# A change to a kernel

A Trainium2 kernel in raw Bass. Each change is traced through the code before it is run; then its result is given, and at the end why.

## The inputs

From the reference program:

~~~python
kernel_name = 'mk_sandwich_d1_jaxref_r8_1efdc5'
~~~

The reference program's inputs, by name, type and shape:

~~~text
L0_attn_in_sequence_bwc: float32 [2, 2048, 128]
L0_attn_projection_1nck: float32 [1, 16, 128, 8]
L0_attn_halves: float32 [16, 28]
L0_attn_diagonals_nk: float32 [16, 8]
L0_attn_mixer_w: float32 [128, 128]
L0_attn_mixer_b: float32 [128]
L0_ffn_gate_w: float32 [8, 128]
L0_ffn_beta: float32 [8]
L0_ffn_gate_proj_w: float32 [8, 128, 256]
L0_ffn_up_proj_w: float32 [8, 128, 256]
L0_ffn_down_proj_w: float32 [8, 256, 128]
L0_ffn_shared_gate_w: float32 [1, 128, 256]
L0_ffn_shared_up_w: float32 [1, 128, 256]
L0_ffn_shared_down_w: float32 [1, 256, 128]
~~~

## The kernel

This version passes the check below. Parts that the changes do not touch are left out, as marked.

~~~python
from contextlib import ExitStack
import concourse.bass as bass
from concourse import mybir
F32 = mybir.dt.float32
F32R = mybir.dt.float32r
BF16 = mybir.dt.bfloat16
I32 = mybir.dt.int32
U32 = mybir.dt.uint32
ALU = mybir.AluOpType
ACT = mybir.ActivationFunctionType
AX = mybir.AxisListType
P = 128
G = 4
EPS = 1e-5
TOPK = 2
def build_sandwich(nc, x, proj, halves, diag, mixer_w, mixer_b, gate_w, beta,
                   wg, wu, wd, sg, su, sd, out):
    B, W, C = x.shape
    H, K = diag.shape
    E, _, M = wg.shape
    MC = M // P
    TPB = W // P
    QS = TPB // G
    STEPS = B * QS
    TILES = B * TPB
    T = B * W
    assert C == P and H * K == P and B == 2 and TOPK * M == 4 * P and STEPS == E
    REGION = T + P
    ROW = P + 4
    EMPTY_REGION = E * REGION
    UNROLL = 12
    SLOTS = -(-((TOPK * T + E * (P - 1)) // P) // UNROLL) * UNROLL
    NOWHERE = TOPK * T
    SRC = 4
    SENT = 16 * G * TOPK
    x_v = x.rearrange("b (p j) c -> p b j c", p=P)
    out_v = out.rearrange("b (p j) c -> p b j c", p=P)
    with ExitStack() as ctx:
        def sb(name, shape, dt=F32):
            return ctx.enter_context(nc.sbuf_tensor(name, shape, dt))
        def sem(name):
            return ctx.enter_context(nc.semaphore(name))
# ... lines 43 to 45 left out
        X = sb("X", [P, B, TPB, C])
        xnT = sb("xnT", [P, B, TPB * P])
        x1 = sb("x1", [P, B, TPB, C])
        ysh = sb("ysh", [P, B, TPB, C])
        ids = sb("ids", [P, TOPK, B, TPB], I32)
        gu_f = sb("gu_f", [P, E + 1, 2 * M])
        gu_hi = sb("gu_hi", [P, E, 2 * M], F32R)
# ... lines 53 to 58 stand in the diff
        ones_b = sb("ones_b", [P, P], BF16)
        iota8 = sb("iota8", [P, E])
        centre = sb("centre", [P, P])
        ones_row = sb("ones_row", [1, P])
        ones_r = sb("ones_r", [1, P], F32R)
# ... lines 64 to 66 left out
        upto = sb("upto", [1, E, E])
        regbase = sb("regbase", [P, E])
        mhalf = sb("mhalf", [P, 2, G])
        table_in = sb("table_in", [P, G])
        empty_row = sb("empty_row", [P, ROW])
        Wc = sb("Wc", [P, H, K])
        WT = sb("WT", [P, P])
        mix = sb("mix", [P, C])
        mixT = sb("mixT", [P, C])
        mixb = sb("mixb", [P, 1])
        ucomp = sb("ucomp", [P, K])
        dcomp = sb("dcomp", [P, 1])
# ... lines 79 to 82 left out
        LT = sb("LT", [P, P])
        gw = sb("gw", [E, C])
        gwT = sb("gwT", [P, E])
        beta_bc = sb("beta_bc", [P, E])
        S_sb = [sb(f"S_sb{b}", [P, P]) for b in range(B)]
        T1 = [sb(f"T1_{b}", [P, P]) for b in range(B)]
        Gm = [sb(f"Gm{b}", [P, P]) for b in range(B)]
        R_sb = [sb(f"R_sb{b}", [P, P]) for b in range(B)]
        A_sb = [sb(f"A_sb{b}", [P, P]) for b in range(B)]
# ... lines 92 to 95 left out
        rstd1 = sb("rstd1", [P, STEPS, G])
        shift1 = sb("shift1", [P, STEPS, G])
        sumsq = [sb(f"sumsq{u}", [P, G]) for u in range(2)]
        vpe = [sb(f"vpe_{u}", [P, 2, G]) for u in range(2)]
        rstd = [sb(f"rstd_{u}", [P, 2, G]) for u in range(2)]
        st3 = [sb(f"st3_{u}", [P, G, 6]) for u in range(2)]
        mv3 = [sb(f"mv3_{u}", [P, G, 2]) for u in range(2)]
        src = [sb(f"src{u}", [P, TOPK, G, ROW]) for u in range(SRC)]
# ... lines 104 to 111 stand in the diff
        chosen = sb("chosen", [P, G, TOPK, E])
        picked = sb("picked", [P, G, TOPK, E])
        mask = sb("mask", [P, G + 1, E], BF16)
# ... lines 115 to 118 left out
        pad_row = sb("pad_row", [1, E], I32)
        cnt = sb("cnt", [1, E])
        cnti = sb("cnti", [1, E], I32)
        ntiles_i = sb("ntiles_i", [1, E], I32)
        ntiles = sb("ntiles", [1, E])
# ... lines 124 to 131 stand in the diff
        row_g = sb("row_g", [1, SLOTS])
        row_i = sb("row_i", [1, SLOTS], I32)
        rowt = [sb(f"rowt{v}", [P, ROW]) for v in range(UNROLL)]
# ... lines 135 to 143 left out
        first_y = X
        second_y = xnT[:].rearrange("p b (t c) -> p b t c", c=C)
        bank = [ctx.enter_context(nc.psum_tensor(f"bank{i}", [P, 512], F32)) for i in range(8)]
        xnT_ps = bank[4:6]
        S_ps = [bank[6 + b][:, 0:P] for b in range(B)]
        chain_ps = [bank[6 + b][:, P:2 * P] for b in range(B)]
        LT_ps = bank[2][:, 0:P]
        gwT_ps = bank[3][:, 2 * P:2 * P + E]
        WT_ps = bank[3][:, 0:P]
# ... lines 153 to 158 stand in the diff
        lg_ps = bank[3][:, 0:G * E].rearrange("p (i e) -> p i e", i=G)
        pre_ps = bank[3][:, 128:128 + (G + 1) * E].rearrange("p (i e) -> p i e", i=G + 1)
        gate_ps = [bank[4], bank[6]]
        up_ps = [bank[5], bank[7]]
        rowT_ps = bank[0:2]
# ... lines 164 to 167 left out
        x_in = [sem(f"x_in{n}") for n in range(STEPS)]
        attn_w_in = sem("attn_w_in")
        metric_in = sem("metric_in")
        router_w_in = sem("router_w_in")
        shared_in = sem("shared_in")
        gu_in = sem("gu_in")
# ... lines 174 to 179 stand in the diff
        prep_sb = sem("prep_sb")
        bias_ready = sem("bias_ready")
        metric_ready = sem("metric_ready")
# ... lines 183 to 189 left out
        xn_done = sem("xn_done")
        gram_tr = sem("gram_tr")
        gram_done = sem("gram_done")
        xnT_done = sem("xnT_done")
        chain_mm = [sem(f"chain_mm{b}") for b in range(B)]
        chain_sb = [sem(f"chain_sb{b}") for b in range(B)]
# ... lines 196 to 202 stand in the diff
        vpe3_done = sem("vpe3_done")
        xt_done = sem("xt_done")
        xT_tr = sem("xT_tr")
# ... lines 206 to 219 left out
        hid_done = sem("hid_done")
        ysh_mm = sem("ysh_mm")
        ysh_done = sem("ysh_done")
        down_c = sem("down_c")
# ... lines 224 to 253 left out
        def after(eng, s, value):
            if not isinstance(value, int) or value > 0:
                eng.wait_ge(s, value)
# ... lines 257 to 268 left out
        def tiles(t, s):
            return t[:, s // QS, s % QS * G:(s % QS + 1) * G]
        def tile(t, s, i):
            return t[:, s // QS, s % QS * G + i, :]
        def bc(ap, axis, shape):
# ... lines 274 to 289 stand in the diff
            sp.dma_start(gu_f[:, 0:E, 0:M], wg.rearrange("e h m -> h e m")).then_inc(gu_in, 16)
            sp.dma_start(gu_f[:, 0:E, M:2 * M], wu.rearrange("e h m -> h e m")).then_inc(gu_in, 16)
            for e in range(E):
                sp.dma_start(down[:, e, :, :], wd[e].rearrange("(a p) h -> p a h", p=P)).then_inc(down_in, 16)
            sp.wait_ge(route_consts, 1)
            sp.dma_start(rows_d[EMPTY_REGION:EMPTY_REGION + P, :], empty_row[:]).then_inc(empty_out, 16)
            pad_at = [sp.alloc_register(f"pad_at{e}") for e in range(E)]
            sp.wait_ge(pad_ready, 1)
            sp.reg_load(pad_at, pad_row[0:1, 0:E])
            for e in range(E):
                row = sp.snap(pad_at[e], min_val=0, max_val=EMPTY_REGION)
                sp.dma_start(rows_d[bass.ds(row, P), :], empty_row[:]).then_inc(pads_out, 16)
            sp.wait_ge(tables, 1)
            for u in range(SRC):
                sp.wait_ge(rows_out[u], SENT * STEPS // SRC)
            sp.wait_ge(empty_out, 16)
            sp.wait_ge(pads_out, 16 * E)
# ... lines 307 to 327 left out
        def _(gp):
            done = [0]
            def link(ins):
                done[0] += 1
                ins.then_inc(pool_chain, 1)
                gp.wait_ge(pool_chain, done[0])
# ... lines 334 to 336 left out
            link(nc.gpsimd.affine_select(out=ident[:], in_=ident[:], compare_op=ALU.not_equal, fill=1.0,
                                         base=0, pattern=[[-1, P]], channel_multiplier=1))
# ... lines 339 to 341 left out
            link(nc.gpsimd.affine_select(out=headmask[:], in_=headmask[:], compare_op=ALU.is_ge, fill=0.0,
                                         base=0, pattern=[[-K, H], [0, K]], channel_multiplier=1))
            link(nc.gpsimd.affine_select(out=headmask[:], in_=headmask[:], compare_op=ALU.is_ge, fill=0.0,
                                         base=K - 1, pattern=[[K, H], [0, K]], channel_multiplier=-1))
# ... lines 346 to 357 left out
            def ln1(s):
                gp.wait_ge(mv1_done, s + 1)
                nc.gpsimd.tensor_scalar(nmean1[:, s, :], mv1[:, s, :, 0], -1.0, None, ALU.mult)
                gp.wait_ge(vpe1_done, s + 1)
                link(nc.gpsimd.tensor_tensor(rstd1[:, s, :], vpe1[:, s, :], mhalf[:, 0, :], ALU.pow))
                nc.gpsimd.tensor_tensor(shift1[:, s, :], nmean1[:, s, :], rstd1[:, s, :],
                                        ALU.mult).then_inc(ln1_done, 1)
            for s in range(QS):
                ln1(s)
            gp.wait_ge(metric_in, 16 * K)
            nc.gpsimd.tensor_tensor(ubig[:].rearrange("p (h k) -> p h k", h=H),
                                    bc(ucomp[:], 1, [P, H, K]), headmask[:], ALU.mult).then_inc(metric_ready, 1)
# ... lines 370 to 407 stand in the diff
            def store(j, v):
                gp.wait_ge(eo_done, j * UNROLL + v + 1)
                gp.sem_inc(waits_apart, 1)
# ... lines 411 to 415 left out
            for n, (s, at, count) in enumerate(units):
                u = n % 2
                after(gp, sum_done, n - 1)
                gp.wait_ge(sumsq4_done, n + 1)
                nc.gpsimd.tensor_scalar(vpe[u][:, 1, 0:count], sumsq[u][:, 0:count], 1.0 / P, EPS, ALU.mult,
                                        ALU.add).then_inc(ln4_c, 1)
                gp.wait_ge(ln4_c, 2 * n + 1)
                nc.gpsimd.tensor_tensor(rstd[u][:, 1, 0:count], vpe[u][:, 1, 0:count], mhalf[:, 0, 0:count],
# ... lines 424 to 452 stand in the diff
                nc.scalar.activation(S_sb[b][:], S_ps[b], ACT.Copy).then_inc(chain_sb[b], 1)
            def chain_copy(b, n, dst):
                act.wait_ge(chain_mm[b], n)
                nc.scalar.activation(dst[b][:], chain_ps[b], ACT.Copy).then_inc(chain_sb[b], 1)
            def LT_copy():
                act.wait_ge(LT_mm, 1)
                nc.scalar.activation(LT[:], LT_ps, ACT.Copy).then_inc(LT_sb, 1)
            def squares(i):
                act.wait_ge(attn_mm, i + 1)
                after(act, vpe2_done, i - 1)
                for n in range(G):
                    last = nc.scalar.activation(junk[i % 2][:, n, :], attn_ps[i][:, n * P:(n + 1) * P], ACT.Square,
                                                accum_out=sumsq[i % 2][:, n:n + 1])
                last.then_inc(sumsq_done, 1)
            def xT_copy(i):
                act.wait_ge(xT_tr, i + 1)
                after(act, gu_mm, (i - 1) * MC)
                nc.scalar.activation(xT[i % 2][:], xT_ps[:, :], ACT.Copy).then_inc(xT_sb, 1)
            def tanh(i):
                act.wait_ge(lgb_done, i + 1)
                after(act, prob_c, (i - 1) * 2)
                nc.scalar.activation(th[i % 2][:], lg_ps, ACT.Tanh, scale=0.5).then_inc(th_done, 1)
            def second_rows(i):
                act.wait_ge(xt_done, (i + 1) * G)
                nc.scalar.activation(src[i % SRC][:, 1, :, 0:P], src[i % SRC][:, 0, :, 0:P],
                                     ACT.Copy).then_inc(src_x_done, 1)
            def silu(i, a):
                act.wait_ge(gu_mm, i * MC + a + 1)
                after(act, hid_done, (i - 1) * MC + a + 1)
                nc.scalar.activation(silT[a][:], gate_ps[a][:, :], ACT.Silu).then_inc(silu_done, 1)
            def ysh_copy(i):
                act.wait_ge(ysh_mm, i + 1)
                nc.scalar.activation(tiles(ysh, i).rearrange("p i c -> p (i c)"), ysh_ps[:, :],
                                     ACT.Copy).then_inc(ysh_done, 1)
            def high(e):
                nc.scalar.activation(gu_hi[:, e, :], gu_f[:, e, :], ACT.Copy).then_inc(gu_hi_done, 1)
            def centre_down(e, n):
                for a in range(MC):
                    last = nc.scalar.activation(down_junk[:, a, :], down[:, e, a, :], ACT.Copy, scale=-1.0 / C,
                                                accum_out=down_nmean[:, e, a:a + 1])
                last.then_inc(down_c, 1)
                act.wait_ge(down_c, 2 * n + 1)
                for a in range(MC):
# ... lines 496 to 544 stand in the diff
                after(act, slot_mm, r - 3)
                nc.scalar.activation(rh[v % 4][:], rowT_ps[v % 2][:, 0:P], ACT.Copy).then_inc(rh_done, 1)
            def routed(j, v):
                r = j * UNROLL + v
                if not isinstance(r, int) or r < SLOTS:
# ... lines 550 to 554 left out
                if not isinstance(r, int) or 1 <= r <= SLOTS:
# ... lines 556 to 558 left out
                    nc.scalar.activation(hidT[w].rearrange("p a t -> p (a t)"), hidT_ps[w],
                                         ACT.Copy).then_inc(hidT_done, 1)
# ... lines 561 to 576 left out
        def _(dve):
            def stats1(s):
                dve.wait_ge(x_in[s], 16)
                for i in range(G):
                    nc.vector.bn_stats(st1[s % 2][:, i, :], tile(X, s, i)).then_inc(st1_w, 1)
                for i in range(G):
                    dve.wait_ge(st1_w, s * G + i + 1)
                    last = nc.vector.bn_aggr(mv1[:, s, i, :], st1[s % 2][:, i, :])
                last.then_inc(mv1_done, 1)
                dve.wait_ge(mv1_done, s + 1)
                nc.vector.tensor_scalar(vpe1[:, s, :], mv1[:, s, :, 1], EPS, None, ALU.add).then_inc(vpe1_done, 1)
            def xnT_copy(s):
                dve.wait_ge(gram_tr, s + 1)
                nc.vector.tensor_copy(xnT[:, s // QS, s % QS * G * P:(s % QS + 1) * G * P],
                                      xnT_ps[s % 2][:, :]).then_inc(xnT_done, 1)
            def head_blocks(b):
# ... lines 593 to 604 stand in the diff
            nc.vector.tensor_tensor(metric[:], ubigT_ps, udiag[:], ALU.add).then_inc(metric_ready, 1)
            xnT_copy(3)
            dve.wait_ge(bias_ready, 1)
# ... lines 608 to 622 stand in the diff
                        scalar=rstd[(i - 1) % 2][:, 1, n:n + 1], in1=tile(X, i, n), op0=ALU.mult, op1=ALU.add
                    ).then_inc(x1_done, 1)
                for n in range(G):
                    dve.wait_ge(x1_done, i * G + n + 1)
                    nc.vector.bn_stats(st3[i % 2][:, n, :], tile(x1, i, n)).then_inc(st3_w, 1)
                for n in range(G):
                    dve.wait_ge(st3_w, i * G + n + 1)
# ... lines 630 to 639 stand in the diff
                                            rstd[i % 2][:, 0, n:n + 1], ALU.subtract, ALU.mult).then_inc(xt_done, 1)
            def choose(i):
                CH = 3
                def link(ins, n):
                    ins.then_inc(choose_c, 1)
                    dve.wait_ge(choose_c, i * CH + n)
                dve.wait_ge(logits_mm, i + 1)
                nc.vector.tensor_tensor(lgb[:], lg_ps, bc(beta_bc[:], 1, [P, G, E]), ALU.add).then_inc(lgb_done, 1)
# ... lines 648 to 663 left out
                nc.vector.tensor_reduce(weight[:], picked[:], axis=AX.X, op=ALU.add).then_inc(prob_c, 1)
            def places(i):
# ... lines 666 to 673 left out
                nc.vector.tensor_tensor(picked[:], chosen[:], bc(place[:], 2, [P, G, TOPK, E]),
                                        ALU.mult).then_inc(place_c, 1)
                nc.vector.tensor_copy(src[u][:, :, :, P:P + 1].rearrange("p k i a -> p k (i a)").bitcast(I32),
                                      ids[:, :, i // QS, i % QS * G:(i % QS + 1) * G])
                dve.wait_ge(place_c, i * 3 + 2)
                with nc.allow_low_precision(reason="whole numbers below 2 ** 24"):
                    nc.vector.tensor_reduce(slot[u][:], picked[:], axis=AX.X, op=ALU.add).then_inc(src_done, 1)
                nc.vector.tensor_tensor(carry[:], carry[:], pre_ps[:, G, :], ALU.add).then_inc(place_c, 1)
# ... lines 682 to 689 stand in the diff
                                        ALU.subtract).then_inc(gu_lo_done, 1)
            def make_tables():
                n = [0]
                def link(ins):
                    n[0] += 1
                    ins.then_inc(tab_c, 1)
                    dve.wait_ge(tab_c, n[0])
# ... lines 697 to 710 left out
                link(nc.vector.scalar_tensor_tensor(out=row_g[:], in0=iota_t[:], scalar=float(P), in1=row_f[:],
                                                    op0=ALU.mult, op1=ALU.add))
                nc.vector.tensor_scalar(row_i[:], row_g[:], float(EMPTY_REGION), None, ALU.min).then_inc(tables, 1)
            variance2(0)
# ... lines 715 to 749 stand in the diff
                                        ALU.subtract).then_inc(rl_done, 1)
            def routed(j, v):
                r = j * UNROLL + v
                if not isinstance(r, int) or r < SLOTS:
                    dve.wait_ge(slot_silu, r + 1)
                    after(dve, hidT_tr, r - 1)
                    nc.vector.tensor_tensor(hid[v % 2], sgate[v % 2], gu_ps[v % 2][:, M:2 * M],
                                            ALU.mult).then_inc(slot_hid, 1)
                if not isinstance(r, int) or r + 2 < SLOTS:
                    row_low(*unit_at(j, v + 2))
                if not isinstance(r, int) or r >= 2:
                    w = (v - 2) % UNROLL
                    dve.wait_ge(y_mm, r - 1)
                    nc.vector.tensor_scalar(eo[w][:], y_ps[w % 2], rowt[w][:, P + 1:P + 2], None,
                                            ALU.mult).then_inc(eo_done, 1)
# ... lines 765 to 767 left out
            for n in range(UNITS + 3):
# ... lines 769 to 772 left out
                if n >= 3:
# ... lines 774 to 776 left out
                    for i in range(count):
                        last = nc.vector.scalar_tensor_tensor(
                            out=tile(first_y, s, at + i), in0=z_ps[m][:, i * P:(i + 1) * P],
                            scalar=rstd[m % 2][:, 1, i:i + 1], in1=tile(x1, s, at + i), op0=ALU.mult, op1=ALU.add)
                    last.then_inc(sum_done, 1)
# ... lines 782 to 806 stand in the diff
                pe.wait_ge(chain_sb[b], n)
                mm(chain_ps[b], left, right, start=True, stop=True).then_inc(chain_mm[b], 1)
            def metric_T():
                pe.wait_ge(metric_ready, 1)
                nc.tensor.transpose(ubigT_ps, ubig[:], ident[:]).then_inc(ubigT_mm, 1)
            def metric_W():
                pe.wait_ge(metric_ready, 3)
                pe.wait_ge(prep_sb, 1)
                mm(LT_ps, metric[:], WT[:], start=True, stop=True).then_inc(LT_mm, 1)
            def attention(i):
                b = i // QS
                if i == 0:
                    pe.wait_ge(bias_ready, 2)
                if i % QS == 0:
                    pe.wait_ge(chain_sb[b], 5)
                pe.wait_ge(xnT_done, i + 1)
                if i >= 2:
                    pe.wait_ge(x1_done, (1 if i == 2 else i) * G)
                for part in (bias_hi, bias_lo):
                    mm(attn_ps[i][:, :], ones_r[:], part[:].rearrange("a i c -> a (i c)"), start=part is bias_hi,
                       stop=False, skip_group_check=True)
                for n in range(G):
                    at = (i % QS * G + n) * P
# ... lines 830 to 852 stand in the diff
                    if n == 0:
                        after(pe, xT_sb, i)
                    last = nc.tensor.transpose(xT_ps[:, n * P:(n + 1) * P], src[i % SRC][:, 0, n, 0:P], ident[:])
# ... lines 856 to 862 left out
            def prefix(i):
                pe.wait_ge(mask_done, i + 1)
                pe.wait_ge(th_done, i + 1)
                mm(pre_ps, below[:], mask[:], start=True, stop=False)
                for n in range(G):
                    last = mm(pre_ps[:, n + 1:G + 1, :], ones_b[:], bc(mask[:, n, :], 1, [P, G - n, E]),
                              start=False, stop=n == G - 1)
                last.then_inc(prefix_mm, 1)
            def shared(i, a):
                if i == 0 and a == 0:
                    pe.wait_ge(shared_in, 48)
                    pe.wait_ge(xnT_done, STEPS)
                if i == 0 and a == 1:
                    for b in range(B):
                        pe.wait_ge(chain_sb[b], 5)
                after(pe, hid_done, (i - 1) * MC + a + 1)
# ... lines 879 to 917 stand in the diff
            pe.wait_ge(down_c, 2 * (E + 1))
            def row_T(j, v):
                pe.wait_ge(row_in[v], j * 16 + 16)
                after(pe, rl_done, j * UNROLL + v - 1)
                nc.tensor.transpose(rowT_ps[v % 2][:, 0:P], rowt[v][:, 0:P], ident[:]).then_inc(rowT_tr, 1)
# ... lines 923 to 931 left out
            def routed(j, v):
                r = j * UNROLL + v
                u = v % 2
                if not isinstance(r, int) or r < SLOTS:
                    e = expert(v)
                    hi, lo = rh[v % 4][:], rl[v % 4][:]
# ... lines 938 to 1014 left out
~~~

## The check

Each version is built for the chip and then run in the instruction-level simulator with its race detector on. The run must end, and the outputs must be finite and agree with the reference within bounds. A version can fail by a data race, a semaphore race, a deadlock, NaN or inf, wrong values, a read of memory that it has not written, or a refusal by the build. The simulator fills memory that was never written with NaN and refuses most reads of bytes that still belong to an earlier tile. The race detector takes semaphore waits and drains, with what follows from them, as order. Queue order serves between TensorE's matmuls and transposes, except in the row-tile case below; on another engine it does not order a compute instruction's write after an earlier compute instruction's read, whatever the distance. It also counts as data races, when nothing orders them, two engines on one PSUM bank and 32-partition quadrant, reads included; two matmuls from different row tiles of one tiling mode into one bank and quadrant; and two Pool instructions in which different Q7 cores both read or both write the same 16 partitions, the cores being counted from each operand's start partition. A wait on an engine's compute instruction covers its earlier compute instructions. Most reads of SBUF or PSUM bytes last written under another tensor's name are refused, padding included.

## Change 1, to the kernel above

~~~diff
--- before.py
+++ after.py
@@ -53,6 +53,7 @@
         gu_lo = sb("gu_lo", [P, E, 2 * M], F32R)
         down = sb("down", [P, E + 1, MC, C])
         down_nmean = sb("down_nmean", [P, E + 1, MC])
+        warm = sb("warm", [P, G * P], BF16)
         ident = sb("ident", [P, P])
         headmask = sb("headmask", [P, H, K])
         below = sb("below", [P, P], BF16)
@@ -104,8 +105,10 @@
         slot = [sb(f"slot{u}", [P, G, TOPK], U32) for u in range(SRC)]
         xT = [sb(f"xT{u}", [P, G * P]) for u in range(2)]
         silT = [sb(f"silT{a}", [P, G * P]) for a in range(MC)]
-        hT = [sb(f"hT{u}", [P, MC, G * P]) for u in range(2)]
-        xn = [hT[u // 2][:, u % 2, :].rearrange("p (i c) -> p i c", i=G) for u in range(4)]
+        xn_all = sb("xn_all", [P, 4, G, C])
+        xn = [xn_all[:, u] for u in range(4)]
+        hT = [[X[:, i // QS, i % QS * G:(i % QS + 1) * G, :].rearrange("p i c -> p (i c)"),
+               xnT[:, i // QS, i % QS * G * P:(i % QS + 1) * G * P]] for i in range(STEPS)]
         lgb = sb("lgb", [P, G, E])
         mx = sb("mx", [P, G, 8])
         ix = sb("ix", [P, G, 8], U32)
@@ -124,8 +127,8 @@
         ends8 = sb("ends8", [1, E, E])
         ends = sb("ends", [1, E])
         step_of = sb("step_of", [1, E])
-        past, past_s = (X[0:1, b].rearrange("p t c -> p (t c)")[:, 0:SLOTS * E].rearrange("p (s e) -> p s e", e=E)
-                        for b in range(B))
+        past, past_s = (xn_all[0:1, 2 * n:2 * n + 2].rearrange("p u i c -> p (u i c)")[:, 0:SLOTS * E]
+                        .rearrange("p (s e) -> p s e", e=E) for n in range(2))
         exp_f = sb("exp_f", [1, SLOTS])
         exp_i = sb("exp_i", [1, SLOTS], I32)
         row_f = sb("row_f", [1, SLOTS])
@@ -153,6 +156,7 @@
         mixT_ps = bank[3][:, P:2 * P]
         bias_ps = bank[1][0:1, 0:P]
         ubigT_ps = bank[0][:, 0:P]
+        warm_ps = bank[2]
         ysh_ps = bank[1]
         attn_ps = [bank[1] if i == 1 else bank[0] for i in range(STEPS)]
         xT_ps = bank[2]
@@ -174,6 +178,7 @@
         down_in = sem("down_in")
         zeroed = sem("zeroed")
         pool_chain = sem("pool_chain")
+        warm_set = sem("warm_set")
         consts = sem("consts")
         route_consts = sem("route_consts")
         prep_mm = sem("prep_mm")
@@ -196,7 +201,8 @@
         attn_mm = sem("attn_mm")
         sumsq_done = sem("sumsq_done")
         vpe2_done = sem("vpe2_done")
-        powers_done = sem("powers_done")
+        rstd3_done = sem("rstd3_done")
+        rstd2_done = sem("rstd2_done")
         x1_done = sem("x1_done")
         st3_w = sem("st3_w")
         mv3_done = sem("mv3_done")
@@ -274,16 +280,15 @@
             return ap.unsqueeze(axis).to_broadcast(shape)
         @block.sync
         def _(sp):
-            for s in range(STEPS):
+            for s in range(QS):
                 sp.dma_start(tiles(X, s), tiles(x_v, s)).then_inc(x_in[s], 16)
-            sp.wait_ge(zeroed, 1)
-            sp.dma_start(dcomp[:], diag.rearrange("h (k a) -> (h k) a", a=1),
-                         allow_slow_non_contiguous=True).then_inc(metric_in, 16)
-            off = 0
-            for k in range(K - 1):
-                sp.dma_start(ucomp[k:P:K, k + 1:K], halves[:, off:off + K - 1 - k],
-                             allow_slow_non_contiguous=True).then_inc(metric_in, 16)
-                off += K - 1 - k
+            sp.dma_start(Wc[:], proj[0].rearrange("n c k -> c n k")).then_inc(attn_w_in, 16)
+            sp.dma_start(mix[:], mixer_w).then_inc(attn_w_in, 16)
+            sp.dma_start(mixb[:], mixer_b.rearrange("(c a) -> c a", a=1), allow_slow_non_contiguous=True).then_inc(attn_w_in, 16)
+            for s in range(QS, STEPS):
+                sp.dma_start(tiles(X, s), tiles(x_v, s)).then_inc(x_in[s], 16)
+            sp.dma_start(gw[:], gate_w).then_inc(router_w_in, 16)
+            sp.dma_start(beta_bc[:], bc(beta, 0, [P, E])).then_inc(router_w_in, 16)
             sp.dma_start(gu_f[:, E, 0:M], sg[0]).then_inc(shared_in, 16)
             sp.dma_start(gu_f[:, E, M:2 * M], su[0]).then_inc(shared_in, 16)
             sp.dma_start(down[:, E, :, :], sd[0].rearrange("(a p) h -> p a h", p=P)).then_inc(shared_in, 16)
@@ -370,38 +375,43 @@
             link(nc.gpsimd.tensor_scalar(iddiag[:], ident[:], dcomp[:], None, ALU.mult))
             gp.wait_ge(metric_ready, 1)
             nc.gpsimd.tensor_tensor(udiag[:], ubig[:], iddiag[:], ALU.add).then_inc(metric_ready, 1)
-            for s in range(QS, STEPS):
-                ln1(s)
-            def rest_of_constants():
-                nc.gpsimd.memset(ones_b[:], 1.0)
-                link(nc.gpsimd.memset(below[:], 1.0))
-                link(nc.gpsimd.affine_select(out=below[:], in_=below[:], compare_op=ALU.is_gt, fill=0.0,
-                                             base=0, pattern=[[1, P]], channel_multiplier=-1))
-                link(nc.gpsimd.memset(upto[:], 1.0))
-                link(nc.gpsimd.affine_select(out=upto[:], in_=upto[:], compare_op=ALU.is_ge, fill=0.0,
-                                             base=0, pattern=[[1, E], [-1, E]], channel_multiplier=0))
-                link(nc.gpsimd.memset(empty_row[:], 0.0))
-                nc.gpsimd.memset(empty_row[:, P:P + 1].bitcast(I32), NOWHERE).then_inc(route_consts, 1)
-            def powers(i):
-                u, lo, hi = i % 2, 0 if i >= 0 else 1, 2 if i + 1 < STEPS else 1
-                after(gp, vpe3_done, i + 1)
-                if i + 1 < STEPS:
+            ln1(QS)
+            nc.gpsimd.memset(ones_b[:], 1.0)
+            link(nc.gpsimd.memset(below[:], 1.0))
+            link(nc.gpsimd.affine_select(out=below[:], in_=below[:], compare_op=ALU.is_gt, fill=0.0,
+                                         base=0, pattern=[[1, P]], channel_multiplier=-1))
+            link(nc.gpsimd.memset(upto[:], 1.0))
+            link(nc.gpsimd.affine_select(out=upto[:], in_=upto[:], compare_op=ALU.is_ge, fill=0.0,
+                                         base=0, pattern=[[1, E], [-1, E]], channel_multiplier=0))
+            link(nc.gpsimd.memset(empty_row[:], 0.0))
+            nc.gpsimd.memset(empty_row[:, P:P + 1].bitcast(I32), NOWHERE).then_inc(route_consts, 1)
+            ln1(QS + 1)
+            def powers(i, lo=0, hi=2):
+                u = i % 2
+                if lo == 0:
+                    gp.wait_ge(vpe3_done, i + 1)
+                    after(gp, xt_done, (i - 1) * G)
+                if hi == 2:
                     gp.wait_ge(vpe2_done, i + 2)
-                after(gp, xt_done, (i - 1) * G)
-                after(gp, x1_done, i * G)
-                nc.gpsimd.tensor_tensor(rstd[u][:, lo:hi, :], vpe[u][:, lo:hi, :], mhalf[:, lo:hi, :],
-                                        ALU.pow).then_inc(powers_done, 1)
+                    after(gp, x1_done, i * G)
+                ins = nc.gpsimd.tensor_tensor(rstd[u][:, lo:hi, :], vpe[u][:, lo:hi, :], mhalf[:, lo:hi, :], ALU.pow)
+                if lo == 0:
+                    ins.then_inc(rstd3_done, 1)
+                else:
+                    ins.then_inc(rstd2_done, 1)
             def scatter(i):
                 for n in range(G * TOPK):
                     nc.gpsimd.indirect_dma_start(
                         rows_d, bass.IndirectOffsetOnAxis(ap=slot[i % SRC][:, n // TOPK, n % TOPK:n % TOPK + 1], axis=0),
                         src[i % SRC][:, n % TOPK, n // TOPK, :], None).then_inc(rows_out[i % SRC], 16)
-            powers(-1)
-            rest_of_constants()
-            powers(0)
+            powers(-1, lo=1)
+            ln1(QS + 2)
+            powers(0, hi=1)
+            powers(0, lo=1)
+            ln1(QS + 3)
             for i in range(STEPS):
                 if i + 1 < STEPS:
-                    powers(i + 1)
+                    powers(i + 1, hi=2 if i + 2 < STEPS else 1)
                 gp.wait_ge(src_x_done, i + 1)
                 gp.wait_ge(src_done, i + 1)
                 scatter(i)
@@ -424,29 +434,27 @@
                                         ALU.pow).then_inc(ln4_c, 1)
         @block.scalar
         def _(act):
-            act.dma_start(Wc[:], proj[0].rearrange("n c k -> c n k")).then_inc(attn_w_in, 16)
-            act.dma_start(mix[:], mixer_w).then_inc(attn_w_in, 16)
-            act.dma_start(mixb[:], mixer_b.rearrange("(c a) -> c a", a=1), allow_slow_non_contiguous=True).then_inc(attn_w_in, 16)
-            act.dma_start(gw[:], gate_w).then_inc(router_w_in, 16)
-            act.dma_start(beta_bc[:], bc(beta, 0, [P, E])).then_inc(router_w_in, 16)
             act.wait_ge(zeroed, 1)
             nc.scalar.activation(table_in[:], mhalf[:, 0, :], ACT.Silu)
+            act.dma_start(dcomp[:], diag.rearrange("h (k a) -> (h k) a", a=1),
+                          allow_slow_non_contiguous=True).then_inc(metric_in, 16)
+            off = 0
+            for k in range(K - 1):
+                act.dma_start(ucomp[k:P:K, k + 1:K], halves[:, off:off + K - 1 - k],
+                              allow_slow_non_contiguous=True).then_inc(metric_in, 16)
+                off += K - 1 - k
             def normalise(s, first, last):
                 if first == 0:
                     act.wait_ge(ln1_done, s + 1)
                     after(act, gram_tr, s - 3)
                 for i in range(first, last):
-                    ins = nc.scalar.activation(xn[s % 4][:, i, :], tile(X, s, i), ACT.Identity,
-                                               bias=shift1[:, s, i:i + 1], scale=rstd1[:, s, i:i + 1])
-                if last == G:
-                    ins.then_inc(xn_done, 1)
-            def weights():
-                act.wait_ge(prep_mm, 1)
-                nc.scalar.activation(WT[:], WT_ps, ACT.Copy)
-                nc.scalar.activation(mixT[:], mixT_ps, ACT.Copy)
-                nc.scalar.activation(gwT[:], gwT_ps, ACT.Copy).then_inc(prep_sb, 1)
+                    nc.scalar.activation(xn[s % 4][:, i, :], tile(X, s, i), ACT.Identity, bias=shift1[:, s, i:i + 1],
+                                         scale=rstd1[:, s, i:i + 1]).then_inc(xn_done, 1)
+            def weight_copy(n, dst, of):
+                act.wait_ge(prep_mm, n)
+                nc.scalar.activation(dst[:], of, ACT.Copy).then_inc(prep_sb, 1)
             def bias_copy():
-                nc.scalar.activation(ones_r[:], ones_row[:], ACT.Copy)
+                act.wait_ge(prep_mm, 3)
                 nc.scalar.activation(bias_hi[:], bc(bias_ps, 1, [1, G, C]), ACT.Copy).then_inc(bias_ready, 1)
             def gram_copy(b):
                 act.wait_ge(gram_done, b + 1)
@@ -496,49 +504,58 @@
                     last = nc.scalar.activation(down[:, e, a, :], down[:, e, a, :], ACT.Identity,
                                                 bias=down_nmean[:, e, a:a + 1])
                 last.then_inc(down_c, 1)
+            act.wait_ge(consts, 1)
+            nc.scalar.activation(ones_r[:], ones_row[:], ACT.Copy)
             for s in range(QS):
                 normalise(s, 0, G)
-            weights()
             gram_copy(0)
+            weight_copy(1, WT, WT_ps)
+            weight_copy(2, mixT, mixT_ps)
+            chain_copy(0, 1, T1)
             bias_copy()
-            chain_copy(0, 1, T1)
             LT_copy()
-            normalise(4, 0, 1)
             chain_copy(0, 3, R_sb)
+            weight_copy(4, gwT, gwT_ps)
             chain_copy(0, 4, A_sb)
-            normalise(4, 1, G)
+            normalise(4, 0, G)
             squares(0)
             squares(1)
             normalise(5, 0, G)
+            squares(2)
+            xT_copy(0)
+            second_rows(0)
+            tanh(0)
             normalise(6, 0, G)
-            for i in range(STEPS + 1):
-                if i < STEPS:
-                    xT_copy(i)
-                    second_rows(i)
-                    if i == 0:
-                        normalise(7, 0, G)
-                    tanh(i)
-                    if i == 0:
-                        squares(2)
-                        gram_copy(1)
-                        chain_copy(1, 1, T1)
-                    silu(i, 0)
-                    if i == 0:
-                        chain_copy(1, 3, R_sb)
-                        chain_copy(1, 4, A_sb)
-                    elif i + 2 < STEPS:
-                        squares(i + 2)
-                    silu(i, 1)
-                if i > 0:
-                    ysh_copy(i - 1)
-                if i == 0:
-                    act.wait_ge(shared_in, 48)
-                    centre_down(E, 0)
-                    act.wait_ge(gu_in, 32)
-                    act.wait_ge(down_in, 16 * E)
-                if i < STEPS:
-                    high(i)
-                    centre_down(i, i + 1)
+            normalise(7, 0, G)
+            act.wait_ge(shared_in, 48)
+            centre_down(E, 0)
+            gram_copy(1)
+            act.wait_ge(gu_in, 32)
+            act.wait_ge(down_in, 16 * E)
+            high(0)
+            centre_down(0, 1)
+            for i in range(1, STEPS):
+                xT_copy(i)
+                second_rows(i)
+                tanh(i)
+                if i + 2 < STEPS:
+                    squares(i + 2)
+                if i == 1:
+                    chain_copy(1, 1, T1)
+                    chain_copy(1, 3, R_sb)
+                    chain_copy(1, 4, A_sb)
+                else:
+                    silu(i - 2, 0)
+                    silu(i - 2, 1)
+                if i >= 3:
+                    ysh_copy(i - 3)
+                high(i)
+                centre_down(i, i + 1)
+            for i in range(STEPS - 2, STEPS):
+                for a in range(MC):
+                    silu(i, a)
+                ysh_copy(i - 1)
+            ysh_copy(STEPS - 1)
             def row_high(j, v):
                 r = j * UNROLL + v
                 act.wait_ge(rowT_tr, r + 1)
@@ -593,12 +610,12 @@
                 dve.wait_ge(chain_mm[b], 2)
                 nc.vector.tensor_tensor(Gm[b][:], chain_ps[b], headmask[:].rearrange("p h k -> p (h k)"),
                                         ALU.mult).then_inc(chain_sb[b], 1)
+            nc.vector.memset(warm[:], 0.0).then_inc(warm_set, 1)
             for n in range(QS):
                 stats1(n)
             xnT_copy(0)
             stats1(4)
             xnT_copy(1)
-            stats1(5)
             xnT_copy(2)
             dve.wait_ge(metric_ready, 2)
             dve.wait_ge(ubigT_mm, 1)
@@ -608,15 +625,22 @@
             nc.vector.tensor_tensor(bias_lo[:], bc(bias_ps, 1, [1, G, C]), bias_hi[:].bitcast(F32),
                                     ALU.subtract).then_inc(bias_ready, 1)
             head_blocks(0)
+            stats1(5)
             stats1(6)
             stats1(7)
+            def second_power(i):
+                if i < 2:
+                    dve.wait_ge(rstd2_done, i + 1)
+                else:
+                    dve.wait_ge(rstd3_done, i)
             def variance2(i):
                 dve.wait_ge(sumsq_done, i + 1)
-                after(dve, powers_done, i - 1)
+                if i >= 2:
+                    second_power(i - 2)
                 nc.vector.tensor_scalar(vpe[(i - 1) % 2][:, 1, :], sumsq[i % 2][:], 1.0 / P, EPS, ALU.mult,
                                         ALU.add).then_inc(vpe2_done, 1)
             def residual(i):
-                dve.wait_ge(powers_done, i + 1)
+                second_power(i)
                 for n in range(G):
                     nc.vector.scalar_tensor_tensor(
                         out=tile(x1, i, n), in0=attn_ps[i][:, n * P:(n + 1) * P],
@@ -630,10 +654,10 @@
                     last = nc.vector.bn_aggr(mv3[i % 2][:, n, :], st3[i % 2][:, n, :])
                 last.then_inc(mv3_done, 1)
                 dve.wait_ge(mv3_done, i + 1)
-                after(dve, powers_done, i)
+                after(dve, rstd3_done, i - 1)
                 nc.vector.tensor_scalar(vpe[i % 2][:, 0, :], mv3[i % 2][:, :, 1], EPS, None, ALU.add).then_inc(vpe3_done, 1)
             def normalise(i):
-                dve.wait_ge(powers_done, i + 2)
+                dve.wait_ge(rstd3_done, i + 1)
                 after(dve, rows_out[i % SRC], i // SRC * SENT)
                 for n in range(G):
                     nc.vector.tensor_scalar(src[i % SRC][:, 0, n, 0:P], tile(x1, i, n), mv3[i % 2][:, n, 0:1],
@@ -682,8 +706,7 @@
                 dve.wait_ge(place_c, i * 3 + 3)
             def hidden(i, a):
                 dve.wait_ge(silu_done, i * MC + a + 1)
-                after(dve, ysh_mm, i - 1)
-                nc.vector.tensor_tensor(hT[i % 2][:, a, :], silT[a][:], up_ps[a][:, :], ALU.mult).then_inc(hid_done, 1)
+                nc.vector.tensor_tensor(hT[i][a], silT[a][:], up_ps[a][:, :], ALU.mult).then_inc(hid_done, 1)
             def low(e):
                 dve.wait_ge(gu_hi_done, e + 1)
                 nc.vector.tensor_tensor(gu_lo[:, e, :], gu_f[:, e, :], gu_hi[:, e, :].bitcast(F32),
@@ -715,35 +738,39 @@
             residual(0)
             variance2(1)
             xnT_copy(4)
+            normalise(0)
+            residual(1)
+            variance2(2)
+            dve.wait_ge(router_w_in, 32)
+            dve.wait_ge(route_consts, 1)
+            choose(0)
             xnT_copy(5)
-            for i in range(STEPS + 1):
-                if i < STEPS:
-                    normalise(i)
+            places(0)
+            for i in range(1, STEPS):
+                normalise(i)
                 if i + 1 < STEPS:
                     residual(i + 1)
-                if i == 0:
+                if i == 1:
                     xnT_copy(6)
-                    dve.wait_ge(router_w_in, 32)
-                    dve.wait_ge(route_consts, 1)
+                choose(i)
+                if i == 1:
+                    xnT_copy(7)
+                else:
+                    hidden(i - 2, 0)
+                places(i)
+                if i + 2 < STEPS:
+                    variance2(i + 2)
                 if i == 1:
                     head_blocks(1)
-                if i < STEPS:
-                    choose(i)
-                if i == 0:
-                    xnT_copy(7)
-                if i > 0 and i < STEPS:
-                    hidden(i - 1, 0)
-                if i < STEPS:
-                    places(i)
-                if i + 2 < STEPS:
-                    variance2(i + 2)
+                else:
+                    hidden(i - 2, 1)
                 if i == STEPS - 1:
                     make_tables()
-                if i > 0:
-                    if i == STEPS:
-                        hidden(i - 1, 0)
-                    hidden(i - 1, 1)
-                    low(i - 1)
+                low(i - 1)
+            for i in range(STEPS - 2, STEPS):
+                for a in range(MC):
+                    hidden(i, a)
+            low(STEPS - 1)
             def row_low(j, v):
                 dve.wait_ge(rh_done, j * UNROLL + v + 1)
                 nc.vector.tensor_tensor(rl[v % 4][:], rowT_ps[v % 2][:, 0:P], rh[v % 4][:].bitcast(F32),
@@ -782,25 +809,28 @@
         @block.tensor
         def _(pe):
             mm = nc.tensor.matmul
-            pe.wait_ge(consts, 1)
             Wf = Wc[:].rearrange("p h k -> p (h k)")
+            def warm_up(n):
+                for _ in range(n):
+                    mm(warm_ps[:, :], warm[:, 0:P], warm[:], start=True, stop=True)
             def weights():
                 pe.wait_ge(attn_w_in, 48)
+                nc.tensor.transpose(WT_ps, Wf, ident[:]).then_inc(prep_mm, 1)
+                mm(mixT_ps, mix[:], centre[:], start=True, stop=True).then_inc(prep_mm, 1)
+                mm(bias_ps, mixb[:], centre[:], start=True, stop=True).then_inc(prep_mm, 1)
+            def router_weights():
                 pe.wait_ge(router_w_in, 32)
-                nc.tensor.transpose(WT_ps, Wf, ident[:])
-                mm(mixT_ps, mix[:], centre[:], start=True, stop=True)
-                mm(bias_ps, mixb[:], centre[:], start=True, stop=True)
                 nc.tensor.transpose(gwT_ps, gw[:], ident[0:E, 0:E]).then_inc(prep_mm, 1)
             def gram(s):
                 b = s // QS
-                pe.wait_ge(xn_done, s + 1)
                 for i in range(G):
+                    pe.wait_ge(xn_done, s * G + i + 1)
                     last = mm(S_ps[b], xn[s % 4][:, i, :], xn[s % 4][:, i, :], start=s % QS == 0 and i == 0,
                               stop=i == G - 1, skip_group_check=True)
-                if s % QS == QS - 1:
-                    last.then_inc(gram_done, 1)
-                after(pe, xnT_done, s - 1)
-                for i in range(G):
+                    if s % QS == QS - 1 and i == G - 1:
+                        last.then_inc(gram_done, 1)
+                    if i == 0:
+                        after(pe, xnT_done, s - 1)
                     last = nc.tensor.transpose(xnT_ps[s % 2][:, i * P:(i + 1) * P], xn[s % 4][:, i, :], ident[:])
                 last.then_inc(gram_tr, 1)
             def link(b, n, left, right):
@@ -830,23 +860,27 @@
                     last = mm(attn_ps[i][:, n * P:(n + 1) * P], xnT[:, b, at:at + P], A_sb[b][:], start=False, stop=True,
                               skip_group_check=True)
                 last.then_inc(attn_mm, 1)
+            pe.wait_ge(warm_set, 1)
+            warm_up(18)
+            pe.wait_ge(consts, 1)
             gram(0)
             gram(1)
+            gram(2)
+            gram(3)
             weights()
-            gram(2)
             metric_T()
-            gram(3)
             link(0, 1, S_sb[0][:], Wf)
+            link(0, 2, Wf, T1[0][:])
             metric_W()
-            link(0, 2, Wf, T1[0][:])
+            router_weights()
+            pe.wait_ge(prep_sb, 2)
             link(0, 3, Gm[0][:], mixT[:])
             pe.wait_ge(LT_sb, 1)
             link(0, 4, LT[:], R_sb[0][:])
             attention(0)
+            attention(1)
             gram(4)
-            attention(1)
-            gram(5)
-            gram(6)
+            attention(2)
             def rows_T(i):
                 for n in range(G):
                     pe.wait_ge(xt_done, i * G + n + 1)
@@ -879,39 +913,48 @@
                 for part, at in ((gate_ps[a], a * P), (up_ps[a], M + a * P)):
                     last = mm(part[:, :], gu_f[:, E, at:at + P], xT[i % 2][:], start=True, stop=True)
                 last.then_inc(gu_mm, 1)
-            def shared_down(i):
-                if i == 0:
-                    pe.wait_ge(down_c, 2)
-                    pe.wait_ge(x1_done, 2 * G)
-                pe.wait_ge(hid_done, (i + 1) * MC)
-                after(pe, ysh_done, i)
-                for n in range(G):
+            def shared_down(i, first, last):
+                if first == 0:
+                    if i == 0:
+                        pe.wait_ge(down_c, 2)
+                        pe.wait_ge(x1_done, 2 * G)
+                    pe.wait_ge(hid_done, (i + 1) * MC)
+                    after(pe, ysh_done, i)
+                for n in range(first, last):
                     for a in range(MC):
-                        last = mm(ysh_ps[:, n * P:(n + 1) * P], hT[i % 2][:, a, n * P:(n + 1) * P],
-                                  down[:, E, a, :], start=a == 0, stop=a == MC - 1)
-                last.then_inc(ysh_mm, 1)
+                        ins = mm(ysh_ps[:, n * P:(n + 1) * P], hT[i][a][:, n * P:(n + 1) * P],
+                                 down[:, E, a, :], start=a == 0, stop=a == MC - 1)
+                if last == G:
+                    ins.then_inc(ysh_mm, 1)
             rows_T(0)
             logits(0)
-            gram(7)
-            attention(2)
+            gram(5)
             pe.wait_ge(route_consts, 1)
             prefix(0)
-            link(1, 1, S_sb[1][:], Wf)
-            shared(0, 0)
-            link(1, 2, Wf, T1[1][:])
-            link(1, 3, Gm[1][:], mixT[:])
-            link(1, 4, LT[:], R_sb[1][:])
-            shared(0, 1)
+            gram(6)
+            gram(7)
             for i in range(1, STEPS):
                 rows_T(i)
+                if i >= 3:
+                    shared_down(i - 3, 0, G // 2)
                 logits(i)
-                shared(i, 0)
-                prefix(i)
                 if i + 2 < STEPS:
                     attention(i + 2)
-                shared(i, 1)
-                shared_down(i - 1)
-            shared_down(STEPS - 1)
+                prefix(i)
+                if i >= 3:
+                    shared_down(i - 3, G // 2, G)
+                if i == 1:
+                    link(1, 1, S_sb[1][:], Wf)
+                    link(1, 2, Wf, T1[1][:])
+                    link(1, 3, Gm[1][:], mixT[:])
+                    link(1, 4, LT[:], R_sb[1][:])
+                shared(i - 1, 0)
+                shared(i - 1, 1)
+            shared_down(STEPS - 3, 0, G)
+            shared(STEPS - 1, 0)
+            shared(STEPS - 1, 1)
+            shared_down(STEPS - 2, 0, G)
+            shared_down(STEPS - 1, 0, G)
             pe.wait_ge(ysh_done, STEPS)
             pe.wait_ge(tables, 1)
             pe.wait_ge(gu_lo_done, E)
~~~

### Trace

1. The diff in order.
   - Adds `warm` ([P,512] bf16). Turns `hT` into views of `X` and `xnT`, and gives `xn` its own buffer `xn_all`. `past` and `past_s` move from `X` to `xn_all`.
   - Adds `warm_ps` (bank 2) and semaphores `warm_set`, `rstd3_done`, `rstd2_done`; the last two replace `powers_done`.
   - sync: new DMA order, now carrying the weight loads. Pool: constants moved, `powers` split. ACT: metric DMAs, per-tile `xn_done`, `weights()` split into `weight_copy(n, ...)` and a new schedule.
   - DVE: `warm` memset, `second_power`, `hidden` into `hT[i][a]`, new schedule. PE: warm-up, `prep_mm` counted per operation, `gram` interleaved, `shared_down` halved, new schedule.

2. Shapes and space. B=2, E=STEPS=8 and C=128 give QS=4, TPB=16, W=2048, T=4096, M=256 and MC=2. The old `hT` took 2×2×512×4 = 8192 bytes; `xn_all` takes 4×4×128×4 = 8192. `warm` adds 1024 bytes, which is small growth. SLOTS is (8192+1016)//128 = 71 rounded up to 72, so `past` needs 72×8 = 576 elements. Two `xn_all` slots hold 1024, so the view fits.

3. Do `past` writes hit `xn` while PE still reads it? `make_tables` runs on DVE at i=7. DVE has by then run `xnT_copy(7)`, which waits `gram_tr` for 8. `gram_tr` is incremented by the last transpose of each `gram`, and matmuls complete in program order by the Trainium skill's TensorE page. All `xn` reads are over.

4. Does `hidden(i, 0)` overwrite live bytes of `X`? Readers of step i of `X` are `stats1`, ACT `normalise` and `residual(i)`. `residual(i)` increments `x1_done`, and DVE itself waits `x1_done` before `bn_stats`. ACT's reads feed `gram(i)` and are covered by `gram_tr` 8, which DVE met at i=1, while `hidden(0, 0)` comes at i=2. For `xnT`, only `attention(i)` reads step i; `attn_mm` leads to `squares(i)`, `sumsq_done` and `variance2(i)`, which precedes `residual(i)`. The new home of `hT` is ordered, and both halves keep their tensors' names.

5. `xn_done` counts. Each `normalise` adds 4, one per tile; `gram(s)` waits `s * G + i + 1`, so 1..4 for s=0, 17..20 for s=4 and 29..32 for s=7. Slot reuse at s=4 waits `gram_tr` 1, which closes `gram(0)`. ACT issues the normalisations in order 0 to 7, so the thresholds agree.

6. The split powers. `powers(-1, lo=1)` sets `rstd2_done` to 1, `powers(0, hi=1)` sets `rstd3_done` to 1, `powers(0, lo=1)` sets `rstd2_done` to 2, and `powers(1)` sets `rstd3_done` to 2. `residual(0)` and `residual(1)` wait `rstd2_done` 1 and 2; `residual(2)` waits `rstd3_done` 2, which is `powers(1)` with hi=2. `normalise(0)` waits `rstd3_done` 1. At the end, `powers(7, hi=1)` raises `rstd3_done` to 8, and `normalise(7)` waits 8. The counts match.

7. Could the new order lock up at the start? `powers(1)` waits `vpe2_done` 3, from `variance2(2)`. That needs `squares(2)`, which needs `attention(2)`. `attention(2)` comes after `gram(4)` and waits `x1_done` 4 (`residual(0)`). `gram(4)` needs ACT `normalise(4, 0, G)`, fed by `ln1(QS)`, ahead of the powers on Pool. No circle appears in these lines.

8. Warm-up. `warm` is written by the DVE memset and read by PE after `warm_set` 1. The 18 matmuls write bank 2, whose next PE writer is `LT_ps` in queue order; no other engine touches bank 2 before `LT_mm`. The operands are legal: bf16 into an fp32 bank of 512 columns.

9. Weight preparation on PE now reads:
   `nc.tensor.transpose(WT_ps, Wf, ident[:]).then_inc(prep_mm, 1)`
   `mm(mixT_ps, mix[:], centre[:], start=True, stop=True).then_inc(prep_mm, 1)`
   `mm(bias_ps, ...).then_inc(prep_mm, 1)`.
   On ACT, `weight_copy(1, WT, WT_ps)` waits `prep_mm` 1 and reads. The banks are `WT_ps = bank[3][:, 0:P]` and `mixT_ps = bank[3][:, P:2 * P]`: one bank, all 128 partitions, different columns.

10. Does anything hold the ACT read of `WT_ps` apart from the `mixT_ps` matmul? `prep_mm` 1 shows only that the transpose has ended; the next matmul on PE writes bank 3 with no wait between. Before it, ACT has waited `gram_done` 1 in `gram_copy(0)`, from `gram(3)`, ahead of `weights()`; that places ACT after the grams, not after the mix matmul. In the other direction, PE's first wait on `prep_sb` is in `metric_W`, after the mix matmul. Nothing orders the two. The Trainium skill's PSUM page says TensorE writing and ScalarE reading one bank and quadrant at once raise a collision even at disjoint columns. The old code had a single `prep_mm` increment after the last of the four operations, so the copy followed every bank 3 write.

11. Neighbours of the same kind. `weight_copy(2, mixT, mixT_ps)` waits 2; the next PE write is to bank 1, and the later bank 3 writer is `gwT` in `router_weights`. Before that PE runs `link(0, 2, ...)`, waiting `chain_sb[0]` at 2, which comes from `chain_copy(0, 1, T1)` on ACT after both copies. That pair closes. `bias_copy` waits `prep_mm` 3, and `attention(0)` waits `bias_ready` 2 before bank 0 is filled, so bank 1 is clear for `attention(1)`. `weight_copy(4, gwT, gwT_ps)` waits 4, and logits use of bank 3 comes much later, after `x1` and `src` depend on `A_sb`, which ACT copies after `gwT`.

12. Metric DMAs on the ACT queue follow `act.wait_ge(zeroed, 1)`, as they did on sync; `metric_in` still totals 16×K. `ones_r` is made after `consts` and covered by `bias_ready`.

13. Weighing. Space, counts, aliasing and progress close on the printed lines. The fault is step 10: the `mixT_ps` matmul and the ACT copy of `WT_ps` share bank 3 in all four quadrants with no order. The missing order holds on every schedule, and the check counts this as a data race. The forecast is a data race, reported during attention-weight preparation.

Verdict before the run: it fails with a data race (chance of passing: 6 in 100).

### Result

The version failed with a data race.

~~~text
PsumBankConflict: PSUM bank conflict (core 0): Activation READ(bank3) and the earlier PE WRITE(bank3) both use PSUM bank 3, partitions 0-31, and nothing orders them: the earlier instruction is PE instruction #52 and engine Activation is only synchronized with PE instructions through #51.
Prior Instruction I-2868 :  PE Matmult out=[dt.float32@bank3_set+128:[[512, 128], [1, 128]]] in=[dt.float32@centre_set:[[128, 128], [1, 128]], dt.float32@mix_set:[[128, 128], [1, 128]]] start_tensor_calc=True stop_tensor_calc=True tile_size=(128, 128) tile_position=(0, 0)  update:S[prep_mm]++1
Current Instruction I-1014 : ACT Activation wait:S[prep_mm]>=1 out=[dt.float32@WT_set:[[128, 128], [1, 128]]] in=[dt.float32@bank3_set:[[512, 128], [1, 128]], 0, 1, 0] func=ActivationFunctionType.Copy  update:S[prep_sb]++1
~~~

## Trying a fix

Step 10 found this fault. The message's PE #52, writing `bank3_set+128`, is the `mixT_ps` matmul; Activation, through its wait `prep_mm` >= 1, is synchronized only through #51, the `WT_ps` transpose. The `WT` copy needs count 2.

~~~diff
--- before.py
+++ after.py
@@ -510,5 +510,5 @@
                 normalise(s, 0, G)
             gram_copy(0)
-            weight_copy(1, WT, WT_ps)
+            weight_copy(2, WT, WT_ps)
             weight_copy(2, mixT, mixT_ps)
             chain_copy(0, 1, T1)
~~~

Count 2 places both copies after the two bank 3 writes. The next one, in `router_weights`, follows `link(0, 2, ...)`, whose `chain_sb[0]` count of 2 comes from ACT after both copies. PE reaches the second increment without waiting for `prep_sb`, so no circle arises, and `prep_sb` keeps its counts. The remaining risk is a later fault in the new schedule that this race hid, perhaps behind left-out waits. Chance of passing: 83 in 100.

The patched version passed the check.

The pass confirms that the ACT read of `WT_ps` now follows the `mixT_ps` matmul, and that no other fault shows in the simulator; the patched version was not run on a chip. The patch cures the fault. The overlap of the `WT` copy with that matmul, which it removes, was the fault itself. In place of the patch, with the `WT` copy left at count 1, a `pe.wait_ge(prep_sb, 1)` between the transpose and the matmul would also order the pair (not run); together with count 2 it would deadlock, since the copy would wait for the matmul and the matmul for the copy.

## Why change 1 failed

The deciding rule is in the check and on the PSUM page of the Trainium skill: a TensorE write and a ScalarE read in one bank and quadrant at once collide, even at disjoint columns. Before the change, the single `prep_mm` increment on the last of the four operations protected the copy. By that page an overlap on a chip raises `PSUM_COLLISION` and mostly gives the reader wrong data, so a chip run could be harmed too, where the two overlap in time (not run).

The trace in hindsight. Step 10 decided it, and step 11's account of the neighbouring pairs holds: the `gwT` write is already ordered after both copies through `chain_sb[0]`, so the patch needed no further wait. Step 12 leans partly on left-out lines, those that set `zeroed` and `consts`. The pass of the patched version supports steps 2 to 8, whose lines it keeps, in the simulator only.

To carry over. When one completion increment after several TensorE writes is split into one per write, check that every TensorE write into the PSUM bank and quadrant that an early-released ScalarE or VectorE access touches, even in other columns, is ordered before or after that access.
